# A change to a kernel

A Trainium2 kernel in raw Bass for eight cores. Each change is traced through the code before it is run; then its result is given, and at the end why.

## The inputs

From the reference program:

~~~python
kernel_name = 'mk_macaron_d1_jaxref_r8_2299a0'
~~~

The reference program's inputs, by name, type and shape, before any split over the cores:

~~~text
L0_attn_x: float32 [4, 1024, 128]
L0_attn_Wq: float32 [128, 128]
L0_attn_bq: float32 [128]
L0_attn_Wk: float32 [128, 128]
L0_attn_bk: float32 [128]
L0_attn_Wv: float32 [128, 128]
L0_attn_bv: float32 [128]
L0_attn_Wo: float32 [128, 128]
L0_attn_bo: float32 [128]
L0_ffn_Wg: float32 [128, 8]
L0_ffn_bg: float32 [8]
L0_ffn_W1: float32 [8, 128, 512]
L0_ffn_b1: float32 [8, 512]
L0_ffn_W2: float32 [8, 512, 128]
L0_ffn_b2: float32 [8, 128]
~~~

## The kernel

This version passes the check below. Parts that the changes do not touch are left out, as marked.

~~~python
from contextlib import ExitStack
import numpy as np
import concourse.bass as bass
import concourse.mybir as mybir
F32 = mybir.dt.float32
F32R = mybir.dt.float32r
U32 = mybir.dt.uint32
ALU = mybir.AluOpType
ACT = mybir.ActivationFunctionType
AX = mybir.AxisListType
P = 128
D = 128
B, S = 4, 1024
CORES = 8
CORES_PER_SEQ = CORES // B
OWN = S // CORES_PER_SEQ
TILES = S // P
EPS = 1e-5
E = 8
F = 512
HC = F // P
CH = 512
CT = CH // P
W_RING = 4
H_RING = 2
C_RING = 4
SPLIT_AHEAD = 3
GATE_AT = 1
BIASES = E * HC + E
OWN_FIRST = HC + 1
BUSY_FFN = 4, 12
BUSY_LOGITS, BUSY_HIDDEN = 3, 2
BUSY = {("max", 0, OWN_FIRST): 5, ("turn_xn", 1): 7, ("project", 1): 3, ("turn_max",): 6}
BUSY |= {("max", 0, n): 2 for n in range(13, 16)} | {("max", 1, n): 1 if n % 4 else 3 for n in range(16)}
BUSY_DEN = 13
UNIT = 2
LAG = 2
H, DH = 16, 8
HG = 4
G = H // HG
SLOT = P // HG
ROWS = SLOT // DH
PARTS = ROWS - 1
SUM_ROW = 1
KT = S // P
QT = OWN // P
HALF = 512
PAIR = 2
RING = 7
QUERY, KEY, QUERY_SWAPPED, KEY_SWAPPED, VALUE = range(5)
MATS = 5
ATT_LOADS = 5 + G
SCALE = 1.0 / float(np.sqrt(DH))
C_ID, C_IOTA = 0, P
C_MB2 = P + CT * E
C_SLOT = C_MB2 + 1
C_END = C_SLOT + HG
def wait(eng, sem, n):
    if n > 0:
        eng.wait_ge(sem, n)
def three_pass(pe, out, lhs, rhs, start, stop, passes=range(3)):
    pairs = ((0, 0), (1, 0), (0, 1))
    for n in passes:
        a, b = pairs[n]
        ins = pe.matmul(out, lhs[a], rhs[b], start=start and n == 0, stop=stop and n == len(pairs) - 1)
    return ins
class Scope:
    def __init__(self, nc, ctx, tag):
        self.nc, self.ctx, self.tag = nc, ctx, tag
    def sb(self, name, shape, dt=F32):
        return self.ctx.enter_context(self.nc.sbuf_tensor(f"{self.tag}_{name}", shape, dt))
    def psum(self, name, shape):
        return self.ctx.enter_context(self.nc.psum_tensor(f"{self.tag}_{name}", shape, F32))
    def sem(self, name):
        return self.ctx.enter_context(self.nc.semaphore(f"{self.tag}_{name}"))
class Kept:
    def __init__(self, nc, ctx):
        k = Scope(nc, ctx, "kept")
        self.x_all = k.sb("x_all", [P, TILES * D])
        self.cst = k.sb("cst", [P, C_END])
        self.ident = self.cst[:, C_ID:C_ID + P]
        self.half_power = k.sb("half_power", [P, CT])
        self.w_hi = k.sb("w_hi", [P, E, 2 * F], F32R)
        self.w_lo = k.sb("w_lo", [P, E, 2 * F], F32R)
        self.wg = k.sb("wg", [P, E])
        self.bg_row = k.sb("bg_row", [1, E])
        self.ones_row = k.sb("ones_row", [1, P])
        self.b_col = k.sb("b_col", [P, BIASES])
        self.e_base = k.sb("e_base", [P, CT, E + 1])
        self.turned = k.sb("turned", [P, HG, S], F32R)
        self.xn_t = self.turned[:, 0:2, :]
        halves = self.turned[:, :, :].rearrange("p (n a) (b s) -> p n (a b) s", n=2, b=2)
        self.xn_keys, self.own_keys = halves[:, 0], halves[:, 1]
        self.region = k.sb("region", [P, W_RING * 2 * F])
        self.raw = [self.region[:, 0:OWN], self.region[:, OWN:OWN + S]]
        self.xn_others = self.region[:, 3 * F:4 * F]
        self.att_w_raw = self.region[:, (W_RING // 2) * 2 * F:][:, 0:MATS * D].rearrange("p (m d) -> p m d", m=MATS)
        self.att_w = [k.sb(f"att_w_{p}", [P, MATS, D], F32R) for p in ("hi", "lo")]
        self.wo = k.sb("wo", [P, G, D])
        self.b_qk = k.sb("b_qk", [P, MATS])
        self.b_v = k.sb("b_v", [1, D])
        self.b_o = k.sb("b_o", [P, D])
        self.rope = k.sb("rope", [P, 2, S])
        self.xn = k.sb("xn", [P, QT, D])
        self.att_stats = k.sb("att_stats", [P, QT, 6])
        self.att_mean_var = k.sb("att_mean_var", [P, QT, 2])
        self.att_var_eps = k.sb("att_var_eps", [P, QT])
        self.att_rstd = k.sb("att_rstd", [P, QT])
        self.high = [k.sb("high_q", [P, OWN], F32R), k.sb("high_k", [P, S], F32R)]
        self.low = [k.sb("low_q", [P, OWN], F32R), k.sb("low_k", [P, S], F32R)]
        self.first_query = k.sb("first_query", [P, OWN], F32R)
        self.neg_max_part = k.sb("neg_max_part", [P, 2, QT, HG])
        self.att_loaded = k.sem("att_loaded")
        self.att_w_split = k.sem("att_w_split")
        self.ln_step = k.sem("ln_step")
        self.var_ready = k.sem("var_ready")
        self.rstd_ready = k.sem("rstd_ready")
        self.xn_ready = k.sem("xn_ready")
        self.xhi_ready = k.sem("xhi_ready")
        self.xlo_ready = k.sem("xlo_ready")
        self.high_ready = [k.sem(f"high_ready{m}") for m in range(2)]
        self.sum_ready = [k.sem(f"sum_ready{m}") for m in range(2)]
        self.low_ready = [k.sem(f"low_ready{m}") for m in range(2)]
        self.first_filled = k.sem("first_filled")
        self.query_placed = [k.sem(f"query_placed{n}") for n in range(2)]
        self.own_placed = [k.sem(f"own_placed{j}") for j in range(HG)]
def part(h):
    return slice(h * OWN, (h + 1) * OWN)
def att_statistics(dve, kept, h):
    base = 2 * QT * h
    for t in range(QT):
        at = slice(h * OWN + t * P, h * OWN + (t + 1) * P)
        dve.bn_stats(kept.att_stats[:, t, :], kept.x_all[:, at]).then_inc(kept.ln_step, 1)
    dve.wait_ge(kept.ln_step, base + QT)
    for t in range(QT):
        dve.bn_aggr(kept.att_mean_var[:, t, :], kept.att_stats[:, t, :]).then_inc(kept.ln_step, 1)
    dve.wait_ge(kept.ln_step, base + 2 * QT)
    dve.tensor_scalar(kept.att_var_eps[:, :], kept.att_mean_var[:, :, 1], EPS, None, ALU.add).then_inc(kept.var_ready, 1)
def att_root(pool, kept, h):
    pool.wait_ge(kept.var_ready, h + 1)
    pool.tensor_tensor(kept.att_rstd[:, :], kept.att_var_eps[:, :], kept.half_power[:, :], ALU.pow).then_inc(kept.rstd_ready, 1)
def att_normalise(dve, kept, h):
    dve.wait_ge(kept.rstd_ready, h + 1)
    for t in range(QT):
        at = slice(h * OWN + t * P, h * OWN + (t + 1) * P)
        dve.tensor_scalar(kept.xn[:, t, :], kept.x_all[:, at], kept.att_mean_var[:, t, 0:1],
                          kept.att_rstd[:, t:t + 1], ALU.subtract, ALU.mult).then_inc(kept.xn_ready, 1)
def project(pe, kept, out, m, h):
    if h == 1:
        return pe.matmul(out, kept.att_w_raw[:, m, :], kept.xn_others, start=True, stop=True)
    return three_pass(pe, out, [w[:, m, :] for w in kept.att_w], [kept.xn_t[:, p, part(h)] for p in range(2)], True, True)
def rotate(dve, kept, m, h, made, swapped, filled, read):
    a, b = kept.low[m][:, part(h)].bitcast(F32), kept.raw[m][:, part(h)]
    high = kept.high[m][:, part(h)]
    for table, (out, bank, w) in enumerate(((a, made, m), (b, swapped, m + 2))):
        dve.wait_ge(*filled[table])
        dve.scalar_tensor_tensor(out, bank, kept.b_qk[:, w:w + 1], kept.rope[:, table, part(h)],
                                 ALU.add, ALU.mult).then_inc(read[table][0], 1)
    for sem, n in read:
        dve.wait_ge(sem, n)
    dve.tensor_tensor(high, a, b, ALU.add).then_inc(kept.high_ready[m], 1)
    dve.wait_ge(kept.high_ready[m], h + 1)
    dve.tensor_tensor(b, a, b, ALU.add).then_inc(kept.sum_ready[m], 1)
    dve.wait_ge(kept.sum_ready[m], h + 1)
    dve.tensor_tensor(kept.low[m][:, part(h)], b, high.bitcast(F32), ALU.subtract).then_inc(kept.low_ready[m], 1)
def keep_busy(pe, out, left, right, n):
    for _ in range(n):
        pe.matmul(out, left, right, start=True, stop=True)
def slot_rows(kept, n):
    return kept.cst[:, C_SLOT:C_SLOT + HG].unsqueeze(2).to_broadcast([P, HG, n])
def place_queries(sp, kept, out, g, done):
    rows = slice(g * P // ROWS, (g + 1) * P // ROWS)
    for r, p in enumerate((kept.high, kept.high, kept.low)):
        sp.dma_start(out[r::ROWS, :].bitcast(F32), p[QUERY][rows, :].bitcast(F32)).then_inc(done, 16)
def place_keys(sp, kept, out, g, j, h, done, low_waited=None):
    rows = slice((g * HG + j) * DH, (g * HG + j + 1) * DH)
    for r, p in ((0, kept.high), (2, kept.high), (1, kept.low)):
        if p is kept.low and low_waited is not None:
            sp.wait_ge(*low_waited)
        sp.dma_start(out[j * SLOT + r:(j + 1) * SLOT:ROWS, j, :].bitcast(F32),
                     p[KEY][rows, part(h)].bitcast(F32)).then_inc(done, 16)
def ffn_phase(nc, tag, kept, n_tokens, ffn, first, c_dram, out_dram):
    NCH = n_tokens // CH
    LAST = NCH * E - 1
    x_all, ident, w_hi, w_lo, xn_t = kept.x_all, kept.ident, kept.w_hi, kept.w_lo, kept.xn_t
    iota = kept.cst[:, C_IOTA:C_IOTA + CT * E].rearrange("p (t e) -> p t e", e=E)
    with ExitStack() as ctx:
# ... lines 188 to 221 left out
        def own_bank(n):
            return h_ps[:, n, :] if n < HC else g_bank[:, :]
# ... lines 224 to 260 left out
        LOADS = 4
        FILLED = 4 * first
        t_uses = [("xn", -1), ("gate", -1)]
        for k in range(NCH):
            more = k + 1 < NCH
            t_uses += [("xn", k)] * more + [("gate", k)] * more + [("y", k)] * more
        t_uses += [("att_xn", NCH), ("att_key", NCH), ("att_query", NCH)] * first + [("y", NCH - 1)]
        def t_use(what, k):
            return t_uses.index((what, k))
        UNITS = HC // UNIT
        def unit(n):
            return slice(n * UNIT, (n + 1) * UNIT)
        def added(i):
            k, e = divmod(i, E)
            return k * (E - 1) + e
        def tokens(k):
            return slice(k * CH, (k + 1) * CH)
        def bodies(body):
            for k in range(NCH):
                body(k, first_chunk=k == 0, last=k == NCH - 1)
        block = ctx.enter_context(nc.Block())
        @block.sync
        def _(sp):
            def store_rows(k):
                sp.wait_ge(t_drained, t_use("gate", k - 1) + 1)
                sp.dma_start(c_dram[k], c_rows[:, :]).then_inc(c_stored, 16)
                sp.wait_ge(c_stored, 16 * (k + 1))
            def widen(i):
                k, e = divmod(i, E)
                if i >= C_RING:
                    sp.wait_ge(y_scaled, i - C_RING + 1)
                sp.dma_start(c_wide[:, i % C_RING, :], c_dram[k][e, :].partition_broadcast(P)).then_inc(c_copied[i % C_RING], 16)
# ... lines 293 to 333 left out
            else:
                store_rows(0)
                for i in range(E):
                    widen(i)
                sp.wait_ge(t_drained, t_use("y", 0) + 1)
                sp.dma_start(out_dram.rearrange("(t p) d -> p t d", p=P),
                             x_all[:, tokens(0)].rearrange("p (t d) -> p t d", d=D)).then_inc(stored, 16)
# ... lines 341 to 347 left out
                pool.memset(kept.ones_row[:, :], 1.0).then_inc(filled, 1)
                pool.memset(kept.first_query[:, :].bitcast(F32), 0.0).then_inc(kept.first_filled, 1)
                pool.wait_ge(filled, FILLED)
            def root(k):
                pool.wait_ge(var_ready, k + 1)
                pool.tensor_tensor(rstd[:, :], var_eps[:, :], kept.half_power[:, :], ALU.pow).then_inc(rstd_ready, 1)
            def exponential(k):
                pool.wait_ge(shift_ready, 2 * (k + 1))
                pool.tensor_tensor(e_logit[:, :, :], kept.e_base[:, :, :], shifted[:, :, :], ALU.pow).then_inc(exp_ready, 1)
            root(0)
            exponential(0)
            for k in range(1, NCH):
                root(k)
                exponential(k)
            if first:
                att_root(pool, kept, 0)
        @block.vector
        def _(dve):
            steps = [0]
            def step(ins):
                ins.then_inc(dve_step, 1)
                steps[0] += 1
            def settled():
                dve.wait_ge(dve_step, steps[0])
            def layernorm_stats(k):
                for t in range(CT):
                    step(dve.bn_stats(stats[:, t, :], x_all[:, k * CH + t * P:k * CH + (t + 1) * P]))
                settled()
                for t in range(CT):
                    step(dve.bn_aggr(mean_var[:, t, :], stats[:, t, :]))
                settled()
                dve.tensor_scalar(var_eps[:, :], mean_var[:, :, 1], EPS, None, ALU.add).then_inc(var_ready, 1)
            def layernorm_apply(k):
                dve.wait_ge(rstd_ready, k + 1)
                for t in range(CT):
                    dve.tensor_scalar(xn[:, t, :], x_all[:, k * CH + t * P:k * CH + (t + 1) * P], mean_var[:, t, 0:1],
                                      rstd[:, t:t + 1], ALU.subtract, ALU.mult).then_inc(xn_ready, 1)
            def transposed_low(k):
                dve.wait_ge(xhi_ready, k + 1)
                dve.tensor_tensor(xn_t[:, 1, tokens(k)], xn_whole[:, :], xn_t[:, 0, tokens(k)].bitcast(F32),
                                  ALU.subtract).then_inc(xlo_ready, 1)
            def wide(ap, n=E):
                return ap.unsqueeze(2).to_broadcast([P, CT, n])
            def gate_shift(k):
                dve.wait_ge(g_filled, k + 1)
                for t in range(CT):
                    step(dve.max(top[:, t, :], g_ps[:, t, :]))
                settled()
                dve.tensor_tensor(shifted[:, :, 0:E], g_ps[:, :, :], wide(top[:, :, 0]), ALU.subtract).then_inc(shift_ready, 1)
                dve.tensor_tensor(shifted[:, :, E], top[:, :, 1], top[:, :, 0], ALU.subtract).then_inc(shift_ready, 1)
            def gate_places(k):
                for t in range(CT):
                    step(dve.max_index(top_at[:, t, :], top[:, t, :], g_ps[:, t, :]))
                settled()
                dve.tensor_copy(top_atf[:, :, :], top_at[:, :, 0:2]).then_inc(logit_read, 1)
                dve.wait_ge(logit_read, k + 1)
                step(dve.tensor_tensor(hit[:, :, :, :], iota.unsqueeze(2).to_broadcast([P, CT, 2, E]),
                                       top_atf[:, :, :].unsqueeze(3).to_broadcast([P, CT, 2, E]), ALU.is_equal))
            def gate_weights(k):
                dve.wait_ge(exp_ready, k + 1)
                settled()
                step(dve.tensor_reduce(e_sum[:, :], e_logit[:, :, 0:E], AX.X, ALU.add))
                step(dve.tensor_scalar(e_two[:, :], e_logit[:, :, E], 1.0, None, ALU.add))
                step(dve.tensor_tensor(second_part[:, :, :], hit[:, :, 1, :], wide(e_logit[:, :, E]), ALU.mult))
                settled()
                step(dve.scalar_tensor_tensor(denominator[:, :], e_sum[:, :], 1e-8, e_two[:, :], ALU.mult, ALU.add))
                step(dve.tensor_tensor(numerator[:, :, :], hit[:, :, 0, :], second_part[:, :, :], ALU.add))
                settled()
                step(dve.reciprocal(reciprocal[:, :], denominator[:, :]))
                settled()
            def gate_combine(k):
                dve.tensor_tensor(comb[:, :, :], numerator[:, :, :], wide(reciprocal[:, :]), ALU.mult).then_inc(comb_ready, 1)
            def scale_result(i):
                k, e = divmod(i, E)
                dve.wait_ge(c_copied[i % C_RING], 16 * (i // C_RING + 1))
                dve.wait_ge(w2_done, i + 1)
                out = y_sum[:, k, :] if e == 0 else y_part[:, i % 2, :]
                dve.scalar_tensor_tensor(out, y_ps[:, i % 2, :], kept.b_col[:, E * HC + e:E * HC + e + 1],
                                         c_wide[:, i % C_RING, :], ALU.add, ALU.mult).then_inc(y_scaled, 1)
            def sum_result(i):
                k, e = divmod(i, E)
                if e == 0:
                    return
                dve.wait_ge(y_scaled, i + 1)
                wait(dve, y_added, added(i - 1))
                dve.tensor_tensor(y_sum[:, k, :], y_sum[:, k, :], y_part[:, i % 2, :], ALU.add).then_inc(y_added, 1)
            def hidden_low(i, n):
                dve.wait_ge(hi_ready, UNITS * i + (n + 1))
                wait(dve, w2_done, i - 1)
                c = unit(n)
                dve.tensor_tensor(h_lo[:, i % 2, c], h[:, i % H_RING, c], h_hi[:, i % 2, c].bitcast(F32),
                                  ALU.subtract).then_inc(lo_ready, 1)
            def add_result(k):
                n = t_use("y", k)
                dve.wait_ge(t_filled, n + 1)
                dve.tensor_tensor(x_all[:, tokens(k)], x_all[:, tokens(k)], t_ps[:, :], ALU.add).then_inc(t_drained, 1)
            def split(e):
                if e < SPLIT_AHEAD:
                    dve.wait_ge(w_high_act, e + 1)
                else:
                    dve.wait_ge(w_loaded[e % W_RING], 32 * (e // W_RING + 1))
                    dve.tensor_copy(w_hi[:, e, :], w_raw[:, e % W_RING, :]).then_inc(w_high, 1)
                    dve.wait_ge(w_high, e - SPLIT_AHEAD + 1)
                dve.tensor_tensor(w_lo[:, e, :], w_raw[:, e % W_RING, :], w_hi[:, e, :].bitcast(F32),
                                  ALU.subtract).then_inc(w_split, 1)
            if first:
                dve.wait_ge(x_first, 16)
            layernorm_stats(0)
            layernorm_apply(0)
            if first:
                split(0)
            transposed_low(0)
            if first:
                split(1)
            gate_shift(0)
            gate_places(0)
            if first:
                split(2)
            def body(k, first_chunk, last):
                for e in range(E):
                    i = k * E + e
                    if i > LAG + 1:
                        scale_result(i - LAG - 1)
                    if not first_chunk and e == LAG:
                        sum_result(i - LAG - 1)
                    if first and last and e == 5:
                        dve.wait_ge(kept.xhi_ready, 1)
                        dve.tensor_tensor(xn_t[:, 1, part(0)], t_ps[:, :], xn_t[:, 0, part(0)].bitcast(F32),
                                          ALU.subtract).then_inc(t_drained, 1)
                    if not last and e == 0:
                        if first:
                            dve.wait_ge(x_rest, 16)
                        layernorm_stats(k + 1)
                    if not last and e == 1:
                        layernorm_apply(k + 1)
                    if not last and e == 3:
                        transposed_low(k + 1)
                    if not last and e == 4:
                        gate_shift(k + 1)
                    for n in range(UNITS):
                        if i > 0:
                            hidden_low(i - 1, n)
                        if n == 0 and i > LAG + 1 and not (not first_chunk and e == LAG):
                            sum_result(i - LAG - 1)
                    if first_chunk and e == GATE_AT:
                        gate_weights(0)
                        gate_combine(0)
                    if i == LAG + 1:
                        scale_result(0)
                    if not first_chunk and e == 2:
                        add_result(k - 1)
                        if first and last:
                            dve.wait_ge(t_drained, t_use("y", k - 1) + 1)
                            att_statistics(dve, kept, 0)
                    if first and last and e == 3:
                        att_normalise(dve, kept, 0)
                    if first and last and e in (5, 6):
                        m, what = ((KEY, "att_key"), (QUERY, "att_query"))[e - 5]
                        n = t_use(what, NCH) + 1
                        rotate(dve, kept, m, 0, t_ps[:, :], g_bank[:, :], ((t_filled, n), (swapped_filled, e - 4)),
                               ((t_drained, n), (swapped_read, e - 4)))
                    if not last and e == 5:
                        gate_places(k + 1)
                    if not last and e == 6:
                        gate_weights(k + 1)
                        gate_combine(k + 1)
                    if first and first_chunk and e + SPLIT_AHEAD < E:
                        split(e + SPLIT_AHEAD)
                    if first and first_chunk and e + SPLIT_AHEAD == E:
                        dve.tensor_copy(kept.own_keys, slot_rows(kept, OWN)).then_inc(kept.first_filled, 1)
                    if first and not first_chunk and e == 0:
                        dve.wait_ge(kept.att_loaded, 16 * ATT_LOADS)
                        dve.tensor_copy(kept.att_w[0][:, :, :], kept.att_w_raw).then_inc(kept.att_w_split, 1)
                        dve.wait_ge(kept.att_w_split, 1)
                        dve.tensor_tensor(kept.att_w[1][:, :, :], kept.att_w_raw,
                                          kept.att_w[0][:, :, :].bitcast(F32), ALU.subtract).then_inc(kept.att_w_split, 1)
            bodies(body)
            def own_maximum(n):
                j, q = divmod(n, QT)
                dve.wait_ge(own_max_filled, n + 1)
                dve.tensor_reduce(kept.neg_max_part[:, 0, q, j:j + 1], own_bank(n), AX.X, ALU.max,
                                  negate=True).then_inc(own_max_read, 1)
            scale_result(LAST - 2)
            hidden_low(LAST, 0)
            sum_result(LAST - 2)
            hidden_low(LAST, 1)
            scale_result(LAST - 1)
            sum_result(LAST - 1)
            if first:
                for n in range(OWN_FIRST - 1):
                    own_maximum(n)
            scale_result(LAST)
            sum_result(LAST)
            if first:
                own_maximum(OWN_FIRST - 1)
            add_result(NCH - 1)
        @block.scalar
        def _(act):
            def transposed_high(k, n):
                act.wait_ge(t_filled, n + 1)
                wait(act, xlo_ready, k)
                wait(act, g_filled, k)
                act.activation(xn_whole[:, :], t_ps[:, :], ACT.Copy).then_inc(t_drained, 1)
                act.wait_ge(t_drained, n + 1)
                act.activation(xn_t[:, 0, tokens(k)], xn_whole[:, :], ACT.Copy).then_inc(xhi_ready, 1)
            def gate_out(k, n):
                act.wait_ge(t_filled, n + 1)
                wait(act, c_stored, 16 * k)
                act.activation(c_rows[:, :], t_ps[0:E, :], ACT.Copy, scale=0.5).then_inc(t_drained, 1)
            def gelu(k, e, n):
                i = k * E + e
                if i >= H_RING:
                    act.wait_ge(lo_ready, UNITS * (i - H_RING) + n + 1)
                for c in range(n * UNIT, (n + 1) * UNIT):
                    act.wait_ge(h_filled, first + HC * i + (c + 1))
                    act.activation(h[:, i % H_RING, c, :], h_ps[:, c, :], ACT.Gelu_apprx_tanh,
                                   bias=kept.b_col[:, e * HC + c:e * HC + c + 1]).then_inc(gelu_done, 1)
            def hidden_high(i, n):
                act.wait_ge(gelu_done, HC * i + (n + 1) * UNIT)
                wait(act, w2_done, i - 1)
                act.activation(h_hi[:, i % 2, unit(n)], h[:, i % H_RING, unit(n)], ACT.Copy).then_inc(hi_ready, 1)
            def weights_high(e):
                act.wait_ge(w_loaded[e % W_RING], 32)
                act.activation(w_hi[:, e, :], w_raw[:, e, :], ACT.Copy).then_inc(w_high_act, 1)
            if first:
                weights_high(0)
                act.wait_ge(h_filled, 1)
                act.activation(kept.b_col[:, :], h_ps[:, HC - 1, 0:BIASES], ACT.Copy).then_inc(b_ready, 1)
            transposed_high(0, t_use("xn", -1))
            if first:
                weights_high(1)
                act.wait_ge(b_ready, 1)
            def body(k, first_chunk, last):
                for e in range(E):
                    i = k * E + e
                    if not last and e == 3:
                        transposed_high(k + 1, t_use("xn", k))
                    for n in range(UNITS):
                        gelu(k, e, n)
                        if first and i == 0 and n == 0:
                            weights_high(2)
                        if first and last and (e, n) == (4, UNITS - 1):
                            act.wait_ge(t_filled, t_use("att_xn", NCH) + 1)
                            act.activation(xn_t[:, 0, part(0)], t_ps[:, :], ACT.Copy).then_inc(kept.xhi_ready, 1)
                        if i > 0:
                            hidden_high(i - 1, n)
                        if first_chunk and (e, n) == (GATE_AT + 1, 0):
                            gate_out(0, t_use("gate", -1))
                        if not last and (e, n) == (E - 1, UNITS - 1):
                            gate_out(k + 1, t_use("gate", k))
            bodies(body)
            for n in range(UNITS):
                hidden_high(LAST, n)
        @block.tensor
        def _(pe):
            def turn(n, ins_of):
                wait(pe, t_drained, n)
                for t in range(CT):
                    ins = ins_of(t)
                ins.then_inc(t_filled, 1)
            def turn_xn(k, n):
                def tile(t):
                    pe.wait_ge(xn_ready, CT * k + t + 1)
                    return pe.transpose(t_ps[:, t * P:(t + 1) * P], xn[:, t, :], ident)
                turn(n, tile)
            def logit_bias(k):
                wait(pe, logit_read, k)
                pe.matmul(g_ps[:, :, :], kept.ones_row[:, :], kept.bg_row[:, :].unsqueeze(1).to_broadcast([1, CT, E]),
                          start=True, stop=False)
            def logits(k, n):
                pe.wait_ge(t_drained, n + 1)
                for t in range(CT):
                    ins = pe.matmul(g_ps[:, t, :], xn_whole[:, t * P:(t + 1) * P], kept.wg[:, :], start=False, stop=t == CT - 1)
                ins.then_inc(g_filled, 1)
            def turn_gate(k, n):
                pe.wait_ge(comb_ready, k + 1)
                turn(n, lambda t: pe.transpose(t_ps[0:E, t * P:(t + 1) * P], comb[:, t, :], ident))
            def turn_result(k):
                pe.wait_ge(y_added, added(k * E + E - 1))
                turn(t_use("y", k), lambda t: pe.transpose(t_ps[:, t * P:(t + 1) * P], y_sum[:, k, t * P:(t + 1) * P], ident))
            def first_product(k, e):
                i = k * E + e
                def block(c, passes):
                    at = slice(c * P, (c + 1) * P)
                    return three_pass(pe, h_ps[:, c, :], [w_hi[:, e, at], w_lo[:, e, at]],
                                      [xn_t[:, p, tokens(k)] for p in range(2)], True, True, passes)
                ahead = range(UNIT if i == 0 else 0)
                for c in ahead:
                    block(c, range(2))
                if i == 0:
                    pe.wait_ge(xlo_ready, 1)
                for c in range(HC):
                    if i > 0:
                        pe.wait_ge(gelu_done, HC * i + (c + 1 - HC))
                    block(c, range(2, 3) if c in ahead else range(3)).then_inc(h_filled, 1)
            def second_product(i):
                e = i % E
                wait(pe, y_scaled, i - 1)
                for c in range(HC):
                    if c % UNIT == 0:
                        pe.wait_ge(lo_ready, UNITS * i + c // UNIT + 1)
                    at = slice(F + c * P, F + (c + 1) * P)
                    ins = three_pass(pe, y_ps[:, i % 2, :], [w_hi[:, e, at], w_lo[:, e, at]],
                                     [h_hi[:, i % 2, c, :], h_lo[:, i % 2, c, :]], c == 0, c == HC - 1)
                ins.then_inc(w2_done, 1)
            if first:
                pe.wait_ge(filled, FILLED)
                keep_busy(pe, h_ps[:, 0, :], kept.wo[:, 0, :], kept.wo[:, :, :].rearrange("p t c -> p (t c)"), BUSY_FFN[0])
                pe.wait_ge(loaded, 16 * LOADS + 16)
                pe.transpose(h_ps[:, HC - 1, 0:BIASES], b_rows[:, :], ident[0:BIASES, 0:BIASES]).then_inc(h_filled, 1)
            logit_bias(0)
            if not first:
                keep_busy(pe, h_ps[:, HC - 1, :], kept.w_hi[:, 0, 0:P], kept.w_hi[:, 0, 0:CH], BUSY_FFN[1])
            turn_xn(0, t_use("xn", -1))
            keep_busy(pe, h_ps[:, 0, :], kept.w_hi[:, 0, 0:P], kept.w_hi[:, 0, 0:CH], 0 if first else BUSY_LOGITS)
            logits(0, t_use("xn", -1))
            keep_busy(pe, h_ps[:, 0, :], kept.w_hi[:, 0, 0:P], kept.w_hi[:, 0, 0:CH], 0 if first else BUSY_HIDDEN)
            if first:
                pe.wait_ge(b_ready, 1)
            pe.wait_ge(xhi_ready, 1)
            def body(k, first_chunk, last):
                for e in range(E):
                    i = k * E + e
                    if first and first_chunk:
                        pe.wait_ge(w_split, e + 1)
                    if not first_chunk and e == 0:
                        pe.wait_ge(xlo_ready, k + 1)
                    first_product(k, e)
                    if first_chunk and e == GATE_AT + 1:
                        turn_gate(0, t_use("gate", -1))
                    if not last and e == E - 1:
                        turn_gate(k + 1, t_use("gate", k))
                    if not first_chunk and e == LAG:
                        turn_result(k - 1)
                    if first and last and e == 4:
                        pe.wait_ge(kept.xn_ready, QT)
                        turn(t_use("att_xn", NCH), lambda t: pe.transpose(t_ps[:, t * P:(t + 1) * P], kept.xn[:, t, :], ident))
                    if first and last and e in (5, 6):
                        m, what = ((KEY, "att_key"), (QUERY, "att_query"))[e - 5]
                        pe.wait_ge(kept.att_w_split, 2)
                        pe.wait_ge(t_drained, t_use(what, NCH))
                        wait(pe, logit_read, NCH)
                        wait(pe, swapped_read, e - 5)
                        project(pe, kept, t_ps[:, :], m, 0).then_inc(t_filled, 1)
                        project(pe, kept, g_bank[:, :], m + 2, 0).then_inc(swapped_filled, 1)
                    if i >= LAG:
                        second_product(i - LAG)
                    if not last and e == 2:
                        turn_xn(k + 1, t_use("xn", k))
                    if not last and e == 3:
                        logit_bias(k + 1)
                        logits(k + 1, t_use("xn", k))
            def own_maximum(n):
                j, q = divmod(n, QT)
                if n == 0:
                    pe.wait_ge(kept.query_placed[0], 16 * PARTS)
                    pe.wait_ge(gelu_done, HC * NCH * E)
                    pe.wait_ge(swapped_read, 2)
                if q == 0:
                    pe.wait_ge(kept.own_placed[j], 16 * PARTS)
                pe.matmul(own_bank(n), kept.first_query[:, q * P:(q + 1) * P], kept.own_keys[:, j, :],
                          start=True, stop=True).then_inc(own_max_filled, 1)
            bodies(body)
            second_product(LAST - 1)
            if first:
                for n in range(OWN_FIRST):
                    own_maximum(n)
            second_product(LAST)
            turn_result(NCH - 1)
def attention_phase(nc, tag, kept):
    x_all, ident = kept.x_all, kept.ident
    with ExitStack() as ctx:
        ph = Scope(nc, ctx, tag)
        BLOCKS = OWN // SLOT
        DEN_STEPS = 4
        query = [kept.first_query, ph.sb("query", [P, OWN], F32R)]
        query_max = ph.sb("query_max", [P, 2, OWN], F32R)
        key_more = ph.sb("key", [P, 4, HG, OWN], F32R)
        keys = [(kept.own_keys, key_more[:, 0]), (key_more[:, 1], key_more[:, 2]), (kept.xn_keys, key_more[:, 3])]
        value = ph.sb("value", [P, KT, H, SLOT])
        neg_max_part = kept.neg_max_part
        neg_max = ph.sb("neg_max", [P, QT, HG])
        max_cols = ph.sb("max_cols", [P, QT, P])
        prob = kept.region[:, :].rearrange("p (k j s) -> p k j s", k=2, j=HG)
        head_sum = ph.sb("head_sum", [P, 2, OWN])
        block_sum = ph.sb("block_sum", [P, BLOCKS, SLOT])
        den_r = ph.sb("den_r", [P, BLOCKS])
        den_back = ph.sb("den_back", [P, OWN])
        ring_ps = ph.psum("ring_ps", [P, RING, OWN])
        o_ps = ph.psum("o_ps", [P, OWN])
        query_filled = ph.sem("query_filled")
        others_filled = ph.sem("others_filled")
        filled = ph.sem("filled")
        key_filled = [ph.sem(f"key_filled{n}") for n in range(len(keys))]
        key_zeroed = ph.sem("key_zeroed")
        value_filled = ph.sem("value_filled")
        pro_filled = ph.sem("pro_filled")
        pro_drained = [ph.sem(f"pro_drained{n}") for n in range(RING)]
        own_placed, query_placed = kept.own_placed, kept.query_placed
        a_filled = ph.sem("a_filled")
        a_drained = ph.sem("a_drained")
        bo_added = ph.sem("bo_added")
        key_placed = [ph.sem(f"key_placed{j}") for j in range(HG)]
        max_joined = ph.sem("max_joined")
        max_ready = ph.sem("max_ready")
        s_filled = ph.sem("s_filled")
        exp_done = ph.sem("exp_done")
        o_done = ph.sem("o_done")
        sum_ready = ph.sem("sum_ready")
        den_step = ph.sem("den_step")
        out_added = ph.sem("out_added")
        head_scaled = ph.sem("head_scaled")
        out_done = ph.sem("out_done")
        UNITS = HG * QT * 2
        PAIRS = HG // PAIR
        POS = PAIRS * KT
        EXPS = PAIR * POS
        def unit(u):
            j, rest = divmod(u, 2 * QT)
            return j, rest // 2, rest % 2
        OWN_AFTER = OWN_FIRST + RING - 2
        start = [("max", 0, n) for n in range(OWN_FIRST, OWN_AFTER)] + [("turn_xn", 1)]
        start += [("project", 1), ("swapped", 1), ("value", 0), ("value", 1)] + [("max", 0, n) for n in range(OWN_AFTER, HG * QT)]
        start += [("max", 1, n) for n in range(HG * QT)] + [("turn_max",)]
        start_place = {u: n for n, u in enumerate(start)}
        def bank_of(u):
            return (start_place[u] - len(start)) % RING
        def start_bank(u):
            return ring_ps[:, bank_of(u), :]
        def start_drained(u):
            return pro_drained[bank_of(u)]
        def start_count(u):
            return sum(bank_of(v) == bank_of(u) for v in start[:start_place[u] + 1])
        def placed(t):
            return 16 * PARTS * (1, 2, 4, 6)[t]
        S_RING = RING // 2
        A_RING = RING - S_RING
        SUMS_AT = 1
        DEN_AT = range(2, 2 + DEN_STEPS)
        OUTPUT_AT, LAST_OUTPUT_AT = 9, POS - 1
        TURN_AT = POS - 2
        TURN, OUTPUT = UNITS, UNITS + 1
        a_uses = [[[] for p in range(POS)] for g in range(G)]
        coming = [(t, u) for t in range(1, G) for u in range(UNITS)]
        for g in range(G - 1):
            for p in range(POS):
                at_once = 3 - p % 2 if g == 0 and p < 12 else 2
                if g == G - 2 and not coming:
                    at_once = 0
                a_uses[g][p] = [coming.pop(0) for n in range(at_once)]
            a_uses[g][TURN_AT].append((g + 1, TURN))
            if g > 0:
                a_uses[g][OUTPUT_AT].append((g, OUTPUT))
        assert not coming
        EARLY = 2
        a_order = [use for g in range(G) for p in range(POS) for use in a_uses[g][p]]
        def place(t, u):
            return a_order.index((t, u))
        def a_bank(n):
            return ring_ps[:, n % A_RING, :]
        def s_bank(n):
            return ring_ps[:, A_RING + n % S_RING, :]
        WIDE = RING // PAIR
        def wide_bank(p):
            return ring_ps[:, p % WIDE * PAIR:(p % WIDE + 1) * PAIR, :]
        def out_tile(s, q):
            if s == G - 1:
                return ring_ps[:, q, 0:D]
            bank = a_bank(place(s + 1, OUTPUT)) if s < G - 2 else ring_ps[:, RING - 1, :]
            return bank[:, q * D:(q + 1) * D]
        def wait_output(eng, s):
            if s < G - 2:
                eng.wait_ge(a_filled, place(s + 1, OUTPUT) + 1)
            else:
                eng.wait_ge(out_done, s - (G - 2) + 1)
        block = ctx.enter_context(nc.Block())
        @block.sync
        def _(sp):
            sp.wait_ge(query_filled, 1)
            place_queries(sp, kept, query[1], 1, query_placed[1])
            sp.wait_ge(others_filled, 1)
            sp.wait_ge(kept.high_ready[KEY], 2)
            for j in range(HG):
                place_keys(sp, kept, keys[0][1], 0, j, 1, key_placed[j], (kept.low_ready[KEY], 2))
            sp.wait_ge(key_filled[1], 2)
# ... lines 833 to 863 left out
            def fill(out):
                pool.memset(out.bitcast(F32), 0.0).then_inc(key_zeroed, 1)
# ... lines 866 to 880 left out
        def _(dve):
            def start_maximum(h, n):
                u = ("max", h, n)
                j, q = divmod(n, QT)
                dve.wait_ge(pro_filled, start_place[u] + 1)
                dve.tensor_reduce(neg_max_part[:, h, q, j:j + 1], start_bank(u), AX.X, ALU.max,
                                  negate=True).then_inc(start_drained(u), 1)
            def maximum(t, u):
                n = place(t, u)
                if u == 0:
                    dve.wait_ge(max_ready, t)
                dve.wait_ge(a_filled, n + 1)
                j, q, h = unit(u)
                dve.tensor_reduce(neg_max_part[:, h, q, j:j + 1], a_bank(n), AX.X, ALU.max,
                                  negate=True).then_inc(a_drained, 1)
            cols = max_cols[:, :, :].rearrange("p q (j c) -> p q j c", c=SLOT)
            def max_columns(t):
                for out in (neg_max[:, :, :], cols[:, :, :, ROWS - 1].bitcast(F32R)):
                    dve.tensor_tensor(out, neg_max_part[:, 0], neg_max_part[:, 1], ALU.min).then_inc(max_joined, 1)
                dve.wait_ge(max_joined, 2 * (t + 1))
                dve.tensor_tensor(cols[:, :, :, 2 * ROWS - 1], neg_max[:, :, :], cols[:, :, :, ROWS - 1],
                                  ALU.subtract).then_inc(max_ready, 1)
            def queries_with_max(t, bank, drained):
                dve.tensor_tensor(query_max[:, t % 2, :], query[t % 2][:, :].bitcast(F32), bank, ALU.add).then_inc(drained, 1)
# ... lines 905 to 943 left out
            def add_output(bank, done):
                dve.wait_ge(bo_added, 1)
                dve.tensor_tensor(x_all[:, part(0)], x_all[:, part(0)], bank, ALU.add).then_inc(done, 1)
            for g in range(G):
                for p in range(POS):
                    for t, u in a_uses[g][p][EARLY if (g, p) == (0, 0) else 0:]:
                        n = place(t, u)
                        if u < UNITS:
                            maximum(t, u)
                        elif u == TURN:
                            dve.wait_ge(a_filled, n + 1)
                            queries_with_max(t, a_bank(n), a_drained)
                        else:
                            dve.wait_ge(a_filled, n + 1)
                            add_output(a_bank(n), a_drained)
                        if u == UNITS - 1:
                            dve.wait_ge(a_drained, place(t, u) + 1)
                            max_columns(t)
# ... lines 962 to 983 left out
            def take_values(h):
                u = ("value", h)
                act.wait_ge(pro_filled, start_place[u] + 1)
                act.wait_ge(value_filled, 2 * (h + 1))
                act.activation(value[:, h * QT:(h + 1) * QT, :, 0::ROWS],
                               start_bank(u).rearrange("p (t h d) -> p t h d", t=QT, h=H), ACT.Copy).then_inc(start_drained(u), 1)
# ... lines 990 to 993 left out
            def take_sums(s):
                act.wait_ge(o_done, KT * (s + 1))
                if s >= 2:
                    wait_output(act, s - 2)
                act.activation(head_sum[:, s % 2, :], o_ps[:, :], ACT.Copy).then_inc(sum_ready, 1)
# ... lines 999 to 1015 left out
        def _(pe):
            def busy(out, n):
                keep_busy(pe, out, kept.w_hi[:, 0, 0:P], kept.w_hi[:, 0, 0:OWN], n)
# ... lines 1019 to 1053 left out
            def maximum(t, u):
                n = place(t, u)
                j, q, h = unit(u)
                wait(pe, a_drained, n - A_RING + 1)
                if u == 0:
                    pe.wait_ge(query_placed[t % 2], 16 * PARTS * (t // 2 + 1))
                if (q, h) == (0, 0):
                    pe.wait_ge(key_placed[j], placed(t))
                pe.matmul(a_bank(n), query[t % 2][:, q * P:(q + 1) * P], keys[t % len(keys)][h][:, j, :],
                          start=True, stop=True).then_inc(a_filled, 1)
            def turn_max(t):
                n = place(t, TURN)
                wait(pe, a_drained, n - A_RING + 1)
                pe.wait_ge(max_ready, t + 1)
                for q in range(QT):
                    ins = pe.transpose(a_bank(n)[:, q * P:(q + 1) * P], max_cols[:, q, :], ident)
                ins.then_inc(a_filled, 1)
            def take(g, p, n):
                for t, u in a_uses[g][p][n:n + 1]:
                    if u < UNITS:
                        maximum(t, u)
                    elif u == TURN:
                        turn_max(t)
                    else:
                        output(t - 1)
# ... lines 1079 to 1095 left out
            def sums(g, k):
                pe.wait_ge(exp_done, g * EXPS + HG * (k + 1))
                if k == 0:
                    wait(pe, sum_ready, g)
                    if g == 0:
                        for h in range(2):
                            pe.wait_ge(start_drained(("value", h)), start_count(("value", h)))
                for j in range(HG):
                    ins = pe.matmul(o_ps[j * SLOT:(j + 1) * SLOT, :], value[:, k, g * HG + j, :], prob[:, k % 2, j, :],
                                    start=k == 0, stop=k == KT - 1)
                ins.then_inc(o_done, 1)
            def output(s):
                if s < G - 2:
                    pe.wait_ge(a_drained, place(s + 1, OUTPUT) - A_RING + 1)
                for q in range(QT):
                    pe.wait_ge(head_scaled, s + 1 + (q if s == G - 1 else 0))
                    ins = pe.matmul(out_tile(s, q), head_sum[:, s % 2, q * P:(q + 1) * P], kept.wo[:, s, :],
                                    start=True, stop=True)
                    if s == G - 1 or q == QT - 1:
                        ins.then_inc(out_done if s >= G - 2 else a_filled, 1)
# ... lines 1116 to 1140 left out
def program(nc, a, out):
    with ExitStack() as ctx:
        kept = Kept(nc, ctx)
        c_dram = [nc.dram_tensor(f"combine_weights{n}", (E, CH), F32, kind="Internal").ap() for n in range(3)]
        ffn_phase(nc, "ffn1", kept, S, a, True, c_dram[0:2], None)
        attention_phase(nc, "attn", kept)
        ffn_phase(nc, "ffn2", kept, OWN, a, False, c_dram[2:], out)
def constants():
    c = np.zeros((P, C_END), np.float32)
    c[:, C_ID:C_ID + P] = np.eye(P)
    c[:, C_IOTA:C_IOTA + CT * E] = np.tile(np.arange(E), CT)
    c[:, C_MB2] = np.arange(P) // E == 1
    c[:, C_SLOT:C_SLOT + HG] = np.arange(P)[:, None] // SLOT == np.arange(HG)
    return c
def token_order(core):
    return np.roll(np.arange(S), -OWN * (core % CORES_PER_SEQ))
def rotary_table(order):
    freq = 1.0 / 10000.0 ** (np.arange(0, DH, 2) / DH)
    freqs = np.concatenate((freq, freq))[::2]
    angle = order[None, :] * np.repeat(freqs, 2)[:, None]
    sign = np.where(np.arange(DH) % 2, 1, -1)[:, None]
    table = np.stack((np.cos(angle), sign * np.sin(angle)), axis=1)
    return np.tile(table, (H, 1, 1)).reshape(P, 2 * S).astype(np.float32)
def shared_arrays(inputs):
    a = {n: np.ascontiguousarray(inputs["L0_ffn_" + n]) for n in ("Wg", "bg", "W1", "b1", "W2", "b2")}
    swapped = np.arange(D) ^ 1
    q, k, v = (inputs["L0_attn_W" + n] for n in "qkv")
    a["W"] = np.stack((q, k, q[:, swapped], k[:, swapped], v))
    q, k, v = (inputs["L0_attn_b" + n] for n in "qkv")
    a["b_qk"] = np.stack((q, k, q[swapped], k[swapped], v), axis=1)
    a["b_v"] = np.ascontiguousarray(inputs["L0_attn_bv"])
    a["b_o"] = np.ascontiguousarray(inputs["L0_attn_bo"])
    a["Wo"] = np.ascontiguousarray(inputs["L0_attn_Wo"])
    a["constants"] = constants()
    return a
def core_arrays(x, core):
    order = token_order(core)
    return {"x": np.ascontiguousarray(x[core // CORES_PER_SEQ][order]), "rope": rotary_table(order)}
def kernel(**inputs):
# ... lines 1180 to 1185 left out
    args = {n: nc.dram_tensor(f"in_{n}", v.shape, mybir.dt.from_np(v.dtype), kind="ExternalInput").ap()
            for n, v in arrays[0].items()}
    out = nc.dram_tensor("out_0", (OWN, D), F32, kind="ExternalOutput").ap()
# ... lines 1189 to 1192 left out
~~~

## The check

Each version is built for the chip and then run in the instruction-level simulator with its race detector on. The run must end, and the outputs must be finite and agree with the reference within bounds. A version can fail by a data race, a semaphore race, a deadlock, NaN or inf, wrong values, a read of memory that it has not written, or a refusal by the build. The simulator fills memory that was never written with NaN and refuses most reads of bytes that still belong to an earlier tile.

## Change 1, to the kernel above

~~~diff
--- before.py
+++ after.py
@@ -25,7 +25,7 @@
 H_RING = 2
 C_RING = 4
 SPLIT_AHEAD = 3
-GATE_AT = 1
+GATE_AT = 2
 BIASES = E * HC + E
 OWN_FIRST = HC + 1
 BUSY_FFN = 4, 12
@@ -480,16 +480,16 @@
                         layernorm_stats(k + 1)
                     if not last and e == 1:
                         layernorm_apply(k + 1)
-                    if not last and e == 3:
+                    if not last and e == 4:
                         transposed_low(k + 1)
-                    if not last and e == 4:
+                    if not last and e == 5:
                         gate_shift(k + 1)
                     for n in range(UNITS):
                         if i > 0:
                             hidden_low(i - 1, n)
                         if n == 0 and i > LAG + 1 and not (not first_chunk and e == LAG):
                             sum_result(i - LAG - 1)
-                    if first_chunk and e == GATE_AT:
+                    if first_chunk and e == 1:
                         gate_weights(0)
                         gate_combine(0)
                     if i == LAG + 1:
@@ -508,7 +508,7 @@
                                ((t_drained, n), (swapped_read, e - 4)))
                     if not last and e == 5:
                         gate_places(k + 1)
-                    if not last and e == 6:
+                    if not last and e == 7:
                         gate_weights(k + 1)
                         gate_combine(k + 1)
                     if first and first_chunk and e + SPLIT_AHEAD < E:
@@ -580,7 +580,7 @@
             def body(k, first_chunk, last):
                 for e in range(E):
                     i = k * E + e
-                    if not last and e == 3:
+                    if not last and e == 4:
                         transposed_high(k + 1, t_use("xn", k))
                     for n in range(UNITS):
                         gelu(k, e, n)
@@ -593,8 +593,8 @@
                             hidden_high(i - 1, n)
                         if first_chunk and (e, n) == (GATE_AT + 1, 0):
                             gate_out(0, t_use("gate", -1))
-                        if not last and (e, n) == (E - 1, UNITS - 1):
-                            gate_out(k + 1, t_use("gate", k))
+                        if not first_chunk and (e, n) == (1, 0):
+                            gate_out(k, t_use("gate", k - 1))
             bodies(body)
             for n in range(UNITS):
                 hidden_high(LAST, n)
@@ -673,10 +673,8 @@
                     if not first_chunk and e == 0:
                         pe.wait_ge(xlo_ready, k + 1)
                     first_product(k, e)
-                    if first_chunk and e == GATE_AT + 1:
-                        turn_gate(0, t_use("gate", -1))
-                    if not last and e == E - 1:
-                        turn_gate(k + 1, t_use("gate", k))
+                    if not first_chunk and e == 0:
+                        turn_gate(k, t_use("gate", k - 1))
                     if not first_chunk and e == LAG:
                         turn_result(k - 1)
                     if first and last and e == 4:
@@ -692,9 +690,11 @@
                         project(pe, kept, g_bank[:, :], m + 2, 0).then_inc(swapped_filled, 1)
                     if i >= LAG:
                         second_product(i - LAG)
-                    if not last and e == 2:
+                    if first_chunk and e == GATE_AT:
+                        turn_gate(0, t_use("gate", -1))
+                    if not last and e == 3:
                         turn_xn(k + 1, t_use("xn", k))
-                    if not last and e == 3:
+                    if not last and e == 4:
                         logit_bias(k + 1)
                         logits(k + 1, t_use("xn", k))
             def own_maximum(n):
~~~

### Trace

1. The diff in order.
 - `GATE_AT` goes from 1 to 2. It places `gate_out(0)` on scalar and `turn_gate(0)` on tensor.
 - Vector: `transposed_low(k+1)` moves e 3→4 (`xn_whole`, `xn_t`, `xlo_ready`). `gate_shift(k+1)` moves 4→5 (`g_ps`, `top`, `shifted`).
 - Vector: first-chunk `gate_weights`/`gate_combine` stay at literal e 1. Those for k+1 move 6→7 (`comb`, `comb_ready`).
 - Scalar: `transposed_high(k+1)` moves 3→4 (`t_ps`, `xn_whole`). `gate_out(1)` moves from chunk 0 (7,1) to chunk 1 (1,0) (`c_rows`).
 - Tensor: `turn_gate(1)` moves from chunk 0 e 7 to chunk 1 e 0. `turn_gate(0)` stays at e 2 but follows `second_product(0)`. `turn_xn(1)` moves 2→3, and `logit_bias`/`logits` move 3→4.

2. Order of `t_ps` uses. For ffn1, NCH=2 and `t_uses` is xn-1=0, gate-1=1, xn0=2, gate0=3, y0=4, att_xn=5, att_key=6, att_query=7, y1=8. The tensor queue now issues `turn_xn(0)`, then `turn_gate(0)` (i=2), `turn_xn(1)` (i=3), `turn_gate(1)` (i=8), `turn_result(0)` (i=10), then att_xn at i=12. That is still 0,1,2,3,4,5. Each turn runs `wait(pe, t_drained, n)`, so the t_filled and t_drained counts keep their meaning. For ffn2 the order is 0,1,2 with y0=2.

3. First gate: can `turn_gate(0)` behind `second_product(0)` block? That product needs lo_ready 2, from `hidden_low(0,*)` on vector at i=1, and `wait(pe, y_scaled, -1)` is empty. `comb_ready` 1 comes at vector e 1, after those. Then `gate_out(0)` at scalar (3,0) follows `gelu(0,3,0)`, which needs lo_ready 2·1+0+1=3 (`hidden_low(1,0)`, vector i=2) and `first_product(0,3)`. It also follows `hidden_high(2,0)`, which needs w2_done 1, already issued at tensor i=2. All of that lies before `scale_result(0)`, which vector reaches at the end of i=3 with its wait on c_copied. No cycle.

4. `hidden_low(2,1)` at vector i=3 waits for hi_ready 6, produced by scalar after `gate_out(0)`. That needs only t_filled 2. `first_product(0,3)` needs w_split 4, done by `split(3)` at vector i=0. This closes on the printed engines.

5. A new dependence on the sync queue: `gate_out(0)` now needs vector i=2, so it needs `split(4)` at i=1, whose `w_loaded[0]` count is 64. Formerly it needed vector only to `hidden_low(0,0)`. Were the load of expert 4 queued behind `store_rows(0)`, a cycle would arise. The loading lines (293 to 333) are left out, so that order is not visible. Load 4 presumably reuses a ring slot released by `split(0)`, long before the gate, but no printed line shows it.

6. Next chunk's x. `turn_xn(1)` at tensor i=3 needs t_drained 2 (`gate_out(0)`) and xn_ready 8 (vector e 1). Before it `second_product(1)` needs lo_ready 4, from vector i=2. Scalar at the top of i=4 waits t_filled 3, xlo_ready 1 and g_filled 1, all met. It writes `xn_whole`, then `xn_t[:,0]` after `act.wait_ge(t_drained, n + 1)`. Vector at i=4 first runs `scale_result(1)` (w2_done 2, tensor i=3), then `transposed_low(1)` on xhi_ready 2. Producers precede consumers.

7. Logits. Tensor i=4 runs `first_product(0,4)`, `second_product(2)` (y_scaled 1 from vector i=3; lo_ready 6 from vector i=3), `logit_bias(1)` (logit_read 1, early), then `logits(1)` on t_drained 3. Scalar gave 3 at the top of i=4. Vector at i=5 runs `scale_result(2)` on w2_done 3, then `gate_shift(1)` on g_filled 2. Neither tensor wait asks for vector i=5. The g bank has no other writer until the swapped projection, which carries `wait(pe, logit_read, NCH)`.

8. `gate_shift(1)` and `gate_places(1)` now share i=5. Is `top` settled for `max_index`? `gate_shift` calls `settled()` after the four `dve.max`, and the subtractions only read `top`. The `hit` compare waits logit_read 2. `gate_weights(1)` at i=7 waits exp_ready 2, with Pool triggered by shift_ready 4, and then `settled()` covers `hit`.

9. Could `gate_combine(1)` overwrite `comb` while `turn_gate(0)` reads it? Vector passed `scale_result(0)`, whose c_copied wait follows the c_dram store, t_drained 2 and t_filled 2. The read is finished.

10. Second gate. Tensor i=8: `first_product(1,0)` after xlo_ready 2, then `turn_gate(1)` on comb_ready 2 (vector i=7) and t_drained 3. Vector i=7 needs `scale_result(4)` (w2_done 5, tensor i=6) and `hidden_low(6,*)` (scalar i=7, w2_done 5). Nothing there needs tensor past `first_product(1,0)`, which itself only takes gelu of i=7.

11. `gate_out(1)` at scalar (k=1,e=1,n=0): `gelu` needs lo_ready 2·7+1=15, from `hidden_low(7,0)` at vector i=8; `hidden_high(8,0)` needs w2_done 7, tensor i=8. `second_product(6)` needs y_scaled 5, vector i=7. c_stored 16 protects `c_rows`. The call gives t_drained 4, which `turn_result(0)` at tensor i=10 asks for. Its other need is y_added 7, from vector i=10 through `scale_result(7)` (w2_done 8, tensor i=9). It closes.

12. Later weights reach `c_wide` in time? `scale_result(8)` sits at vector i=11 and needs c_copied[0] 48, after `store_rows(1)`, itself on t_drained 4 from scalar i=9. Vector i=9 and i=10 need only widen(6) and widen(7). The move newly makes `store_rows(1)` depend on `scale_result(5)`, hence widen(5); expert order on sync would satisfy that, though those lines too are left out. The att_loaded wait ends vector i=8, after `hidden_low(7,0)`, so it cannot hold `gate_out(1)` back.

13. ffn2: NCH=1, so every `not last` or `not first_chunk` site is dead. `turn_gate(0)` at i=2, `gate_out(0)` at (3,0) and `scale_result(0)` at the end of i=3 repeat step 3. The printed else branch does `store_rows(0)` and then widens. `t_use("gate", k - 1)` is only evaluated with k=1 in ffn1, so `index` finds its entry.

14. Weighing: no data or semaphore ordering is lost on the printed lines, and no operand changes. The riskiest move is `turn_gate(1)`/`gate_out(1)` across the chunk border, closed by `wait(pe, t_drained, n)` with the unchanged use order and by `wait(act, c_stored, 16 * k)`. The residual risk is a deadlock through the unseen sync order of steps 5 and 12. The forecast is a pass.

Verdict before the run: it passes the check (chance of passing: 84 in 100).

### Result

The version passed the check. It also gave the right result on a Trainium2 chip.

## Why change 1 passed

A near version deadlocked:

~~~text
DeadlockException: Deadlock detected!
simulate(): machine quiescent with 9 timeline(s) still parked — deadlock:
  Core 0: PE waits for ACT, ACT waits for PE.
  Core 0: PE is stuck at I-892 (EventSemaphore, just before kernel.py:611): ffn1_t_drained (Sem137) is 1 and must be >= 2. ACT I-580 (Activation, kernel.py:556) would add 1, but comes 4 instructions after I-573, where ACT is stuck; 7 more instructions would add to it.
  Core 0: ACT is stuck at I-573 (Activation, kernel.py:563): ffn1_h_filled (Sem147) is 13 and must be >= 14. PE I-904 (Matmult, kernel.py:65) would add 1, but comes 8 instructions after I-892, where PE is stuck; 51 more instructions would add to it.
[cut]
~~~

From that version to this one:

~~~diff
--- before.py
+++ after.py
@@ -693,5 +693,5 @@
                     if first_chunk and e == GATE_AT:
                         turn_gate(0, t_use("gate", -1))
-                    if not last and e == 2:
+                    if not last and e == 3:
                         turn_xn(k + 1, t_use("xn", k))
                     if not last and e == 4:
~~~

The easiest place to break is tensor's next-chunk transpose in chunk 0. `turn_xn(1)` takes use 2, and `turn` begins with `wait(pe, t_drained, n)`, so it needs t_drained 2. Count 1 comes from `transposed_high(0)` and count 2 from `gate_out(0)`. With `GATE_AT = 2`, scalar calls `gate_out(0)` at (3, 0), after `gelu(0, 3, 0)`. That gelu's first activation needs h_filled 1 + 4·3 + 1 = 14, which only `first_product(0, 3)` supplies.

In the near version `turn_xn` stood at `e == 2`, ahead of `first_product(0, 3)` on tensor's queue. The message shows both ends: PE parked at ffn1_t_drained 1 of 2, and ACT parked at ffn1_h_filled 13 of 14. Each one's missing increment lies later in the other's stream.

The one differing line, `if not last and e == 3:`, puts the transpose after `first_product(0, 3)`. Those blocks wait for at most gelu_done 12, the gelus of i=2, so scalar reaches `gate_out(0)` and releases tensor. The rule comes from the code and the message: an in-order engine must not wait for an increment that depends on its own later instruction. The chip run was also right.

The trace in hindsight. The forecast was right. Step 6 decides it, with step 3: `turn_xn(1)` at i=3 needs `gate_out(0)`, whose gelu needs `first_product(0,3)`, already issued.

Step 5, "Formerly it needed vector only to `hidden_low(0,0)`", is false: `gate_out(0)` also needed t_filled 2, hence comb_ready 1 from `gate_combine(0)`, after `hidden_low(0,1)`.

Step 13, "only evaluated with k=1 in ffn1", is false: `store_rows(0)` evaluates the same expression at k=0, ffn2 included, and finds ("gate", -1).

Steps 5 and 12 rested on left-out sync lines, step 5 on a "presumably". The pass shows that no deadlock arose there.

To carry over. When a shared bank's drain moves later on one in-order engine, find which product that drain now sits behind, and check that the other engine issues that product before it waits for the drain.
